# A change to a kernel

A Trainium2 kernel in raw Bass. Each change is traced through the code before it is run; then its result is given, and at the end why.

## The kernel

This version passes the check below. Parts that the changes do not touch are left out, as marked.

~~~python
import math
from contextlib import ExitStack
import concourse.bass as bass
from concourse import mybir
F32 = mybir.dt.float32
F32R = mybir.dt.float32r
BF16 = mybir.dt.bfloat16
F16 = mybir.dt.float16
I32 = mybir.dt.int32
ALU = mybir.AluOpType
ACT = mybir.ActivationFunctionType
AX = mybir.AxisListType.X
N = 1250
R = 125
T = N // R
# ... lines 16 to 20 left out
CH = [(0, 418), (418, 416), (834, 416)]
# ... lines 22 to 30 left out
    def sb(self, name, shape, dt=F32):
        return self.ctx.enter_context(self.nc.sbuf_tensor(f"{self.name}_{name}", shape, dt))
    def ps(self, name, shape, dt=F32):
        return self.ctx.enter_context(self.nc.psum_tensor(f"{self.name}_{name}", shape, dt))
    def sem(self, name):
        sem = self.ctx.enter_context(self.nc.semaphore(f"{self.name}_{name}"))
        self.sems.append(sem)
        return sem
# ... lines 39 to 41 left out
        for sem in self.sems:
# ... lines 43 to 47 left out
    def __init__(self, eng, sem, base=0):
        self.eng, self.sem, self.base, self.n = eng, sem, base, 0
# ... lines 50 to 78 left out
def stage_adjacency(nc, c, src_t, dst_t, dst_rows, table_dram, flag_dram, A, AT, at_dram):
# ... lines 80 to 82 left out
    NCH = len(CH)
    UNITS = 2 * NCH
    NG = PASSES * G
    with Stage(nc, "adj") as s:
# ... lines 87 to 112 left out
        sums = s.sb("sums", [1, 2, NG])
# ... lines 114 to 173 left out
        def _(dve):
# ... lines 175 to 196 left out
            link(dve.tensor_copy(sums[:, 0, :], pair_row[:]))
            step, now_in = 1, 0
            while step < NG:
                dve.tensor_copy(sums[:, 1 - now_in, 0:step], sums[:, now_in, 0:step])
                link(dve.tensor_tensor(sums[:, 1 - now_in, step:], sums[:, now_in, step:],
                                       sums[:, now_in, 0:NG - step], ALU.add))
                step, now_in = 2 * step, 1 - now_in
            link(dve.tensor_tensor(sums[:, now_in, :], sums[:, now_in, :], pair_row[:], ALU.subtract))
            link(dve.tensor_copy(group_reg[:, 1, :], pair_row[:]))
            link(dve.tensor_copy(group_reg[:, 2, :], sums[:, now_in, :]))
# ... lines 207 to 234 left out
            def add_up(p, g):
# ... lines 236 to 238 left out
                def add(w, done, free, u0):
                    dve.wait_ge(free, u0 + NCH)
                    for j, (c0, cn) in enumerate(CH):
                        dve.wait_ge(done, u0 + j + 1 + 1)
                        a = Af[:, bass.ds(at + w, 1), c0:c0 + cn].rearrange("p a n -> p (a n)")
# ... lines 244 to 303 left out
        def _(pe):
            def products(p, g, b):
# ... lines 306 to 309 left out
                def window(w, done, free, u0):
                    for j, (c0, cn) in enumerate(CH):
                        pe.wait_ge(free, u0 + j + 1)
                        for k in range(EG):
                            mm = pe.matmul(acc[:, w * NCH + j, 0:cn], oh_dst[:, b, k, w * R:(w + 1) * R],
                                           oh_src[:, b, k, c0:c0 + cn], start=(k == 0), stop=(k == EG - 1))
# ... lines 316 to 332 left out
            for u in range(2 * T):
                st, half = u // 2, u % 2
                if u >= 2:
                    pe.wait_ge(tr_free, u - 1)
                for j in range(5):
                    t = pe.transpose(tr[:, u % 2, j, 0:R], A[:, half * 5 + j, st * R:(st + 1) * R],
# ... lines 339 to 341 left out
        def _(act):
            for u in range(2 * T):
                st, half = u // 2, u % 2
                act.wait_ge(tr_done, u + 1)
                act.activation(AT[:, st, half * 5 * R:(half + 1) * 5 * R].rearrange("p (j r) -> p j r", r=R),
                               tr[:, u % 2, 0:5, 0:R],
                               ACT.Copy).then_inc(tr_free, 1)
# ... lines 349 to 356 left out
def rows(t, n=R):
    return slice(t * n, (t + 1) * n)
# ... lines 359 to 365 left out
def inverse_root(dve, link, y, v, r, factor=1.0):
    link(dve.reciprocal(y, r))
# ... lines 368 to 371 left out
def stage_pre(nc, c, x, w_init_t, w_qkv, norm_w, h_dram, fm, wq, rn):
    with Stage(nc, "pre") as s:
# ... lines 374 to 500 left out
        def _(act):
            act.wait_ge(w_in, 48)
            act.activation(wi[:, 0], wi_raw[:], ACT.Copy).then_inc(wi_hi, 1)
            act.wait_ge(moments, 1)
            act.activation(root[:], var[:], ACT.Sqrt).then_inc(rooted, 1)
            def high_part(t):
                act.wait_ge(turned, t + 1)
                act.activation(fm[:, 0, :, rows(t)], tp[:, t % 2, :, 0:R], ACT.Copy).then_inc(fm_hi, 1)
# ... lines 509 to 523 left out
def stage_qkv(nc, c, fm, wq, rn, q, k_, v2):
    with Stage(nc, "qkv") as s:
# ... lines 526 to 542 left out
        def _(act):
            for t in range(T):
                act.wait_ge(done, 3 * t + 1)
                act.activation(q[:, t, :], acc[:, (3 * t) % 8, :], ACT.Copy, scale=rn[:, t:t + 1]).then_inc(by_act, 1)
                act.wait_ge(done, 3 * t + 3)
                act.activation(v2[:, 0, t, :], acc[:, (3 * t + 2) % 8, :], ACT.Copy, scale=rn[:, t:t + 1])\
# ... lines 549 to 561 left out
def stage_mix(nc, c, x, q, k_, v2, mem_fm, mem_rows, w_out, b_out, out_norm_w, out):
    H, C, NM = 8, 64, 8
    with Stage(nc, "mix") as s:
# ... lines 565 to 583 left out
        qm = s.sb("qm", [R, 2, H])
        qs = s.sb("qs", [R, 2, H])
# ... lines 586 to 641 left out
        heads = lambda ap: ap.rearrange("p (h c) -> p h c", h=H)
# ... lines 643 to 662 left out
        def _(dve):
# ... lines 664 to 695 left out
            def q_cut(t):
                link(dve.tensor_reduce(qm[:, t % 2, :], heads(q[:, t, :]), AX, ALU.max))
                link(dve.tensor_tensor(heads(q[:, t, :]), heads(q[:, t, :]),
                                       qm[:, t % 2, :].unsqueeze(2).to_broadcast([R, H, C]), ALU.subtract))
                cut(q[:, t, :], kc[:, t % 2, :]).then_inc(q_less, 1)
            def q_norm(t):
# ... lines 702 to 704 left out
                link(dve.reciprocal(qs[:, t % 2, :], qs[:, t % 2, :]))
                link(dve.tensor_scalar(qs[:, t % 2, :], qs[:, t % 2, :], float(C) ** -0.5, None, ALU.mult))
                dve.tensor_tensor(heads(q[:, t, :]), heads(q[:, t, :]),
                                  qs[:, t % 2, :].unsqueeze(2).to_broadcast([R, H, C]), ALU.mult)\
# ... lines 709 to 736 left out
            link(dve.reciprocal(den[:], dp[:, :, 0]))
# ... lines 738 to 785 left out
        def _(act):
# ... lines 787 to 798 left out
            for h in range(2):
                a = act.activation(ctx[64 * h:64 * h + 64, 0, :, 64 * h:64 * h + 64],
                                   cp[64 * h:64 * h + 64, :, 64 * h:64 * h + 64], ACT.Copy)
            a.then_inc(ctx_hi, 1)
            def q_high(t):
# ... lines 804 to 806 left out
                act.activation(q2[:, t % 2, 0], qt[:, t % 2, :, 0:R], ACT.Copy).then_inc(q_hi, 1)
# ... lines 808 to 872 left out
def stage_fuse(nc, c, w_fwd, w_bwd, w_self_t, wc_dram):
    with Stage(nc, "fuse") as s:
# ... lines 875 to 893 left out
        part_of = lambda i: slice(K * (1 + i), K * (2 + i))
        own = slice(0, K)
# ... lines 896 to 933 left out
        def _(act):
            for what, l, i in all_steps():
                b = l % 2
                if what == "direction":
                    act.wait_ge(raw_in[b][i], 32 * (l // 2 + 1))
                    free(act, l, i)
                    act.activation(wx[:, 0, i], wx_raw[:, b, i], ACT.Copy).then_inc(hi_x, 1)
                elif what == "own":
# ... lines 942 to 944 left out
                    act.activation(ws[:, 0, own], ws_raw[:, b, own], ACT.Copy).then_inc(hi_self, 1)
                else:
                    for u in range(i * K, (i + 1) * K):
# ... lines 948 to 951 left out
                        act.activation(wo[:, u % 2, 0, :], acc[:, u % 4, :], ACT.Copy).then_inc(hi_o, 1)
# ... lines 953 to 994 left out
def stage_gnn(nc, c, A, AT, wc_dram, h_dram):
    CT = 2
    CN = CT * R
    C = T // CT
# ... lines 999 to 1001 left out
    with Stage(nc, "gnn") as s:
# ... lines 1003 to 1064 left out
        def _(pe):
            for u in range(6):
                i, (c0, cn) = u // 3, CH[u % 3]
                if u >= 4:
                    pe.wait_ge(deg_up, u - 3)
                for t in range(T):
                    p = pe.matmul(agg[:, u % 4].rearrange("p a n -> p (a n)")[:, 0:cn], c["ones16"][0:R, :],
                                  mats[1 + i][:, t, c0:c0 + cn], start=(t == 0), stop=(t == T - 1))
# ... lines 1073 to 1116 left out
        def _(act):
            def high_parts(l, ch):
                act.wait_ge(rows_done, l * T + max(0, (ch - 1) * CT) + 1)
                for v in range(UC):
# ... lines 1121 to 1123 left out
                    if kind == 0:
                        act.wait_ge(unit_done, l * U + u + 1)
                        act.activation(dst, agg[:, u % RING, :, 0:CN], ACT.Copy).then_inc(cat_hi, 1)
                    else:
                        act.wait_ge(mean_ready, l * (U - 2 * C) + ch * (UC - 2) + v - 1)
                        act.activation(dst, mean[:, v % 2], ACT.Copy).then_inc(cat_hi, 1)
# ... lines 1130 to 1139 left out
        def _(dve):
            link = Chain(dve, chain)
            for u in range(6):
                i, (c0, cn) = u // 3, CH[u % 3]
                dve.wait_ge(deg_done, u + 1)
                dve.tensor_scalar(rdeg[:, i, c0:c0 + cn], agg[:, u % 4].rearrange("p a n -> p (a n)")[:, 0:cn],
                                  1.0, None, ALU.max).then_inc(deg_up, 1)
            dve.wait_ge(deg_up, 6)
            link(dve.reciprocal(rdeg[:], rdeg[:]))
# ... lines 1149 to 1152 left out
            def low_parts(l, ch):
                cols = slice(ch * CN, (ch + 1) * CN)
# ... lines 1155 to 1196 left out
def stage_route(nc, c, name, terms, gate_t, gate_b, top, x_out, xn_out, fm, slot_i, weight, table, token_dram):
    NP = max_passes(top)
    NT = len(terms)
    with Stage(nc, name) as s:
# ... lines 1201 to 1314 left out
        def _(act):
            act.wait_ge(moments, 1)
            act.activation(root[:], var[:], ACT.Sqrt).then_inc(rooted, 1)
            for t in range(T):
                act.wait_ge(turned, t + 1)
                act.activation(fm[:, 0, :, rows(t)], tp[:, t % 2, :, 0:R], ACT.Copy).then_inc(fm_hi, 1)
# ... lines 1321 to 1324 left out
        def _(dve):
# ... lines 1326 to 1364 left out
            def weigh(i, kept=None):
# ... lines 1366 to 1374 left out
                link(dve.reciprocal(weight[:, i, :], sm[:]))
# ... lines 1376 to 1380 left out
            if top == 2:
# ... lines 1382 to 1386 left out
                link(dve.reciprocal(sm[:], sm[:]))
# ... lines 1388 to 1440 left out
def stage_experts(nc, c, name, top, F, func, w1, w3, w2, xn_dram, token_dram, table, y_dram):
# ... lines 1442 to 1449 left out
    with Stage(nc, name) as s:
# ... lines 1451 to 1585 left out
        def _(act):
            def split_high(b, total, used):
                act.wait_ge(raw_in[b], total)
                act.wait_ge(part_used, used)
                act.activation(wa[:, b, :, 0], wa_raw[:, b], ACT.Copy).then_inc(w_hi, 1)
                act.activation(wb[:, b, 0], wb_raw[:, b], ACT.Copy).then_inc(w_hi, 1)
            def body(i, o, j_, tiles):
                W, per = tiles * SLOT_ROWS, SLOT_TILES // tiles
                act.wait_ge(unit_done, i * (2 * NF) + 1)
                for u in range(tiles):
                    act.wait_ge(turned, i * SLOT_TILES + (u + 1) * per + 1)
                    act.activation(fm[:, 0, :, rows(u, SLOT_ROWS)],
                                   ring[:, u, :].rearrange("p (k n) -> p k n", k=K)[:, :, 0:SLOT_ROWS], ACT.Copy)\
                       .then_inc(fm_hi, per)
                for f in range(NF):
# ... lines 1601 to 1606 left out
                    act.activation(hT[:, b, 0, 0:W], hv[:, b, 0:W], ACT.Copy).then_inc(h_hi, 1)
# ... lines 1608 to 1612 left out
                act.activation(y[:, 0:tiles, :], yp[:, 0:tiles, :], ACT.Copy).then_inc(y_ready, 1)
# ... lines 1614 to 1702 left out
def stage_turn(nc, c, name, x_dram, norms, out_dram, gain, bias, fm):
    with Stage(nc, name) as s:
# ... lines 1705 to 1728 left out
        def _(sp):
            sp.dma_start(xs[:], x_dram.rearrange("(t p) d -> p t d", p=R)).then_inc(x_in, 16)
            if affine:
                with nc.allow_non_contiguous_dma(reason="two short vectors"):
# ... lines 1733 to 1749 left out
        def _(act):
# ... lines 1751 to 1753 left out
            for t in range(T):
                if affine:
                    act.wait_ge(scaled, t + 1)
                    act.activation(fm[:, 0, :, rows(t)], val[:, t % 2], ACT.Copy).then_inc(fm_hi, 1)
                else:
                    act.wait_ge(turned, t + 1)
                    act.activation(fm[:, 0, :, rows(t)], tp[:, t % 2, :, 0:R], ACT.Copy).then_inc(fm_hi, 1)
# ... lines 1761 to 1791 left out
def stage_heads(nc, c, fm, wq, wk, wv, bq, bk, bv, q2, k2, v2):
    with Stage(nc, "heads") as s:
# ... lines 1794 to 1808 left out
        NCH = len(CH)
        per = K * NCH
        units = [(i, m, ch) for i in range(2) for m in range(K) for ch in range(NCH)] + [(2, t, 0) for t in range(T)]
        first = (0, per, 2 * per, 2 * per + T)
        @block.sync
        def _(sp):
            with nc.allow_non_contiguous_dma(reason="two short vectors"):
                sp.dma_start(bqk[:, 0], by_part(bq)).then_inc(b_in, 16)
                sp.dma_start(bqk[:, 1], by_part(bk)).then_inc(b_in, 16)
            sp.dma_start(bvb[:], bv.partition_broadcast(R)).then_inc(b_in, 16)
            for i, ap in enumerate((wq, wk, wv)):
                if i:
                    sp.wait_ge(w_lo, i)
                sp.dma_start(raw[:], ap.rearrange("(k p) n -> p k n", p=128)).then_inc(raw_in[i], 16)
        @block.gpsimd
        def _(pool):
            for part in range(2):
                for blk in range(1, VB, 3):
                    pool.memset(v2[:, part, :, blk * 64:(blk + 1) * 64].bitcast(F32), 1.0 - part)
            for i in range(3):
                pool.wait_ge(raw_in[i], 16)
                if i:
                    pool.wait_ge(done, first[i])
                pool.tensor_copy(w[:, 0], raw[:]).then_inc(w_hi, 1)
            pool.drain()
        @block.tensor
        def _(pe):
            for u, (i, m, ch) in enumerate(units):
                if u == first[i]:
                    pe.wait_ge(w_lo, i + 1)
                if u >= 4:
                    pe.wait_ge(val_ready, u - 3)
                for k in range(K):
                    if i < 2:
                        c0, cn = CH[ch]
                        cols = rows(m, 128)
                        p = products3(pe, acc[:, u % 4, 0:cn], (w[:, 0, k, cols], w[:, 1, k, cols]),
                                      (fm[:, 0, k, c0:c0 + cn], fm[:, 1, k, c0:c0 + cn]), k == 0, k == K - 1)
                    else:
                        p = products3(pe, acc[0:R, u % 4, :], (fm[:, 0, k, rows(m)], fm[:, 1, k, rows(m)]),
                                      (w[:, 0, k, :], w[:, 1, k, :]), k == 0, k == K - 1)
                p.then_inc(done, 1)
        def place(u, part):
            i, m, ch = units[u]
            if i < 2:
                c0, cn = CH[ch]
                return (q2, k2)[i][:, part, m, c0:c0 + cn], val[:, 0:cn], acc[:, u % 4, 0:cn]
            pairs = lambda ap, n: ap.rearrange("p (g b c) -> p g b c", b=n, c=64)
            return (pairs(v2[:, part, m, :], 3)[:, :, 0:3:2, :], pairs(val[0:R, :], 2), pairs(acc[0:R, u % 4, :], 2))
        @block.scalar
        def _(act):
            for u in range(len(units)):
                dst, v, _ = place(u, 0)
                act.wait_ge(val_ready, u + 1)
                act.activation(dst, v, ACT.Copy).then_inc(hi_ready, 1)
        @block.vector
        def _(dve):
            def low(i):
                dve.wait_ge(w_hi, i + 1)
                dve.tensor_tensor(w[:, 1], raw[:], w[:, 0].bitcast(F32), ALU.subtract).then_inc(w_lo, 1)
            low(0)
            dve.wait_ge(b_in, 48)
            for u, (i, m, ch) in enumerate(units):
                if i and u == first[i]:
                    low(i)
                hi, v, a = place(u, 0)
                lo = place(u, 1)[0]
                dve.wait_ge(done, u + 1)
                if u:
                    dve.wait_ge(lo_ready, u)
                if i < 2:
                    d = dve.tensor_scalar(v, a, bqk[:, i, m:m + 1], (0.125, 1.0)[i], ALU.add, ALU.mult)
                else:
                    d = dve.tensor_tensor(v, a, bvb[:].rearrange("p (g b c) -> p g b c", b=2, c=64), ALU.add)
                d.then_inc(val_ready, 1)
                dve.wait_ge(val_ready, u + 1)
                dve.wait_ge(hi_ready, u + 1)
                dve.tensor_tensor(lo, v, hi.bitcast(F32), ALU.subtract).then_inc(lo_ready, 1)
            dve.wait_ge(lo_ready, len(units))
def stage_attend(nc, c, q2, k2, v2, at_dram, att):
    H = 8
    HALF = [(0, 314), (626, 312)]
    RB = 3
    with Stage(nc, "attend") as s:
        AT = s.sb("AT", [R, T, N], BF16)
# ... lines 1894 to 1899 stand in the diff
        s_done = s.sem("s_done")
        clipped = s.sem("clipped")
        exped = s.sem("exped")
        counted = s.sem("counted")
        p_hi = s.sem("p_hi")
        p_lo = s.sem("p_lo")
# ... lines 1906 to 1915 stand in the diff
        @block.tensor
        def _(pe):
            def scores(u):
                h, half, st = units[u]
                c0, w = HALF[half]
                part = slice(64 * (h % 2), 64 * (h % 2) + 64)
                if u >= RB:
                    pe.wait_ge(clipped, u - RB + 1)
                for a in range(2):
                    cols = slice(c0 + a * w, c0 + (a + 1) * w)
                    p = products3(pe, sp_[:, u % RB, a, 0:w], (k2[part, 0, h // 2, rows(st)], k2[part, 1, h // 2, rows(st)]),
                                  (q2[part, 0, h // 2, cols], q2[part, 1, h // 2, cols]), True, True)
                p.then_inc(s_done, 1)
            def values(u):
                h, half, st = units[u]
                w = HALF[half][1]
                blk = 64 * (3 * (h // 2) + h % 2)
                wh, wl = (v2[:, part, st, blk:blk + 128] for part in range(2))
                pe.wait_ge(p_lo, u + 1)
                if st == 0 and u:
                    pe.wait_ge(o_used, u // T)
                for a in range(2):
                    cols = slice(a * w, (a + 1) * w)
                    p = products3(pe, o[:, a, 0:w], (wh, wl), (p2[:, u % 2, 0, cols], p2[:, u % 2, 1, cols]),
                                  st == 0, st == T - 1)
                p.then_inc(pv_done, 1)
            for u in range(RB):
                scores(u)
            for u in range(NU):
                if u + RB < NU:
                    scores(u + RB)
                values(u)
        @block.vector
        def _(dve):
            def clip(u):
                w = HALF[units[u][1]][1]
                dve.wait_ge(s_done, u + 1)
                if u >= RB:
                    dve.wait_ge(p_lo, u - RB + 1)
                dve.tensor_scalar(two(e[:, u % RB, 0:2 * w], w), sp_[:, u % RB, :, 0:w], -5.0, 5.0, ALU.max, ALU.min)\
                   .then_inc(clipped, 1)
            def low(u):
                w = HALF[units[u][1]][1]
                dve.wait_ge(counted, u + 1)
                dve.wait_ge(p_hi, u + 1)
                if u >= 2:
# ... lines 1962 to 1986 stand in the diff
                w = HALF[units[u][1]][1]
                act.wait_ge(clipped, u + 1)
                act.activation(e[:, u % RB, 0:2 * w], e[:, u % RB, 0:2 * w], ACT.Exp).then_inc(exped, 1)
            for u in range(RB):
                exp(u)
            for u in range(NU):
                w = HALF[units[u][1]][1]
                act.wait_ge(counted, u + 1)
                if u >= 2:
                    act.wait_ge(pv_done, u - 1)
# ... lines 1997 to 2010 stand in the diff
    with Stage(nc, "tail") as s:
        h1 = s.sb("h1", [R, T, D])
        ln = s.sb("ln", [R, T, D])
        a2 = s.sb("a2", [128, 2, K, N], F32R)
        f2 = s.sb("f2", [128, 2, F, N], F32R)
        raw = s.sb("raw", [128, K, D])
        w = s.sb("w", [128, 2, K, D], F32R)
        wf1_raw = raw[:].rearrange("p k n -> p (k n)")[:, 0:K * F * 128].rearrange("p (k n) -> p k n", k=K)
        wf2_raw = raw[:, K - F:K, :]
        wf1 = w[:].rearrange("p a k n -> p a (k n)")[:, :, 0:K * F * 128].rearrange("p a (k n) -> p a k n", k=K)
        wf2 = w[:, :, K - F:K, :]
        bob = s.sb("bob", [R, D])
        b2b = s.sb("b2b", [R, D])
        gnb = s.sb("gnb", [R, D])
        bnb = s.sb("bnb", [R, D])
        gb = s.sb("gb", [128, 2, K])
        bf = s.sb("bf", [128, F])
        val = s.sb("val", [128, 2, 512])
        stats = s.sb("stats", [R, T, 6])
        mv = s.sb("mv", [R, T, 2])
        rstd, var, root = (s.sb(n, [R, T]) for n in ("rstd", "var", "root"))
        acc = s.ps("acc", [128, 4, 512])
        tp = s.ps("tp", [128, 2, K, 128])
        x_in = s.sem("x_in")
        v_in = s.sem("v_in")
        raw_in = s.sem("raw_in")
        raw2_in = s.sem("raw2_in")
        w_hi = s.sem("w_hi")
        w_lo = s.sem("w_lo")
        att_hi = s.sem("att_hi")
        att_lo = s.sem("att_lo")
        chain = s.sem("chain")
        o_done = s.sem("o_done")
        h1_ready = s.sem("h1_ready")
        moments = s.sem("moments")
        rooted = s.sem("rooted")
        ln_ready = s.sem("ln_ready")
        turned = s.sem("turned")
        scaled = s.sem("scaled")
        l_hi = s.sem("l_hi")
        l_lo = s.sem("l_lo")
        f_done = s.sem("f_done")
        f_val = s.sem("f_val")
        f_hi = s.sem("f_hi")
        f_lo = s.sem("f_lo")
        y_done = s.sem("y_done")
        h2_ready = s.sem("h2_ready")
        out_ready = s.sem("out_ready")
        stored = s.sem("stored")
        block = s.block()
        FU = F * NCH
        view = lambda ap: ap.rearrange("(k p) n -> p k n", p=128)
        @block.sync
        def _(sp):
            sp.dma_start(raw[:], view(wo)).then_inc(raw_in, 16)
            sp.dma_start(h1[:], xn_dram.rearrange("(t p) d -> p t d", p=R)).then_inc(x_in, 16)
            for dst, v in ((bob, bo), (b2b, bf2), (gnb, gn), (bnb, bn)):
                sp.dma_start(dst[:], v.partition_broadcast(R)).then_inc(v_in, 16)
            with nc.allow_non_contiguous_dma(reason="short vectors"):
                sp.dma_start(gb[:, 0], by_part(g1)).then_inc(v_in, 16)
                sp.dma_start(gb[:, 1], by_part(b1)).then_inc(v_in, 16)
                sp.dma_start(bf[:], by_part(bf1)).then_inc(v_in, 16)
            sp.wait_ge(w_lo, 1)
            sp.dma_start(wf1_raw, view(w1)).then_inc(raw2_in, 16)
            sp.dma_start(wf2_raw, view(w2)).then_inc(raw2_in, 16)
            sp.wait_ge(out_ready, 2 * T)
            sp.dma_start(out.rearrange("(t p) d -> p t d", p=R), ln[:]).then_inc(stored, 16)
            sp.wait_ge(stored, 16)
        @block.gpsimd
        def _(pool):
            pool.wait_ge(raw_in, 16)
            pool.tensor_copy(w[:, 0], raw[:]).then_inc(w_hi, 1)
            pool.wait_ge(raw2_in, 32)
            pool.wait_ge(o_done, T)
            pool.tensor_copy(wf1[:, 0], wf1_raw)
            pool.tensor_copy(wf2[:, 0], wf2_raw).then_inc(w_hi, 1)
            pool.wait_ge(w_hi, 2)
        @block.tensor
        def _(pe):
            pe.wait_ge(w_lo, 1)
# ... lines 2091 to 2108 left out
            for u in range(FU):
                m, (c0, cn) = u // NCH, CH[u % NCH]
                if u >= 4:
                    pe.wait_ge(f_val, u - 3)
                for k in range(K):
                    cols = rows(m, 128)
                    p = products3(pe, acc[:, u % 4, 0:cn], (wf1[:, 0, k, cols], wf1[:, 1, k, cols]),
                                  (a2[:, 0, k, c0:c0 + cn], a2[:, 1, k, c0:c0 + cn]), k == 0, k == K - 1)
# ... lines 2117 to 2126 left out
        def _(act):
            for k in range(K):
                act.activation(a2[:, 0, k, :], att[:, k, :], ACT.Copy).then_inc(att_hi, 1)
            act.wait_ge(moments, 1)
            act.activation(root[:], var[:], ACT.Sqrt).then_inc(rooted, 1)
            for t in range(T):
                act.wait_ge(scaled, t + 1)
                act.activation(a2[:, 0, :, rows(t)], val[:, t % 2, 0:K * R].rearrange("p (k n) -> p k n", k=K),
                               ACT.Copy).then_inc(l_hi, 1)
            for u in range(FU):
                m, (c0, cn) = u // NCH, CH[u % NCH]
# ... lines 2138 to 2144 left out
                act.activation(f2[:, 0, m, c0:c0 + cn], val[:, u % 2, 0:cn], ACT.Copy).then_inc(f_hi, 1)
# ... lines 2146 to 2148 left out
        def _(dve):
# ... lines 2150 to 2161 left out
            for k in range(K):
                dve.wait_ge(att_hi, k + 1)
                dve.tensor_tensor(a2[:, 1, k, :], att[:, k, :], a2[:, 0, k, :].bitcast(F32), ALU.subtract).then_inc(att_lo, 1)
# ... lines 2165 to 2189 left out
            for u in range(FU):
                m, (c0, cn) = u // NCH, CH[u % NCH]
                dve.wait_ge(f_hi, u + 1)
                dve.tensor_tensor(f2[:, 1, m, c0:c0 + cn], val[:, u % 2, 0:cn], f2[:, 0, m, c0:c0 + cn].bitcast(F32),
# ... lines 2194 to 2209 left out
def stage_qkv_biased(nc, c, fm, w_dram, b_dram, q, k_, vx):
    with Stage(nc, "qkvb") as s:
# ... lines 2212 to 2257 left out
        def _(act):
            for t in range(T):
                act.wait_ge(used, 2 * T + t + 1)
                act.activation(heads(vx[:, 0, t, :])[:, :, 0:64], heads(val[:, t % 2, :]), ACT.Copy).then_inc(v_hi, 1)
# ... lines 2262 to 2281 left out
def stage_features(nc, c, q, k_, vx, out):
    H, C = 8, 64
    ALPHA = 20.0
    PI = 3.141592653589793
    with Stage(nc, "feat") as s:
# ... lines 2287 to 2289 left out
        ss, nrm, inv, root = (s.sb(n, [R, 2, T, H]) for n in ("ss", "nrm", "inv", "root"))
        power = s.sb("power", [R, T, H])
        half_pi = s.sb("half_pi", [R, 1])
        cs = s.sb("cs", [R, 2, 2, D])
        f = s.sb("f", [R, 2, H, 2, C])
        f2 = s.sb("f2", [R, 2, 2, H, 2 * C], F32R)
        kv = s.sb("kv", [128, H, VX])
        kv2 = s.sb("kv2", [128, 2, H, VX], F32R)
        qT = s.sb("qT", [128, 2, 2, H, R], F32R)
        z = s.sb("z", [R, 2, H])
# ... lines 2300 to 2330 left out
        heads = lambda ap: ap.rearrange("p (h c) -> p h c", h=H)
        wide = lambda ap: ap.unsqueeze(2).to_broadcast([R, H, C])
# ... lines 2333 to 2366 left out
        def _(act):
# ... lines 2368 to 2389 left out
            def high(n):
# ... lines 2391 to 2393 left out
                act.activation(f2[:, n % 2, 0], f[:, n % 2].rearrange("p h i c -> p h (i c)"), ACT.Copy).then_inc(f_hi, 1)
# ... lines 2395 to 2401 left out
            act.activation(kv2[:, 0], kv[:], ACT.Copy).then_inc(kv_hi, 1)
            for t in range(T):
                if t + 1 < T:
                    angles(T + t + 1)
                for g in range(2):
# ... lines 2407 to 2409 left out
                    act.activation(qT[:, t % 2, 0, 4 * g:4 * g + 4, :], tp[:, g, :, 0:R], ACT.Copy).then_inc(t_hi, 1)
        @block.vector
        def _(dve):
# ... lines 2413 to 2459 left out
            for t in range(T):
# ... lines 2461 to 2469 left out
                link(dve.reciprocal(z[:, b, :], z[:, b, :]))
# ... lines 2471 to 2475 left out
        def _(pe):
            for n in range(T):
                pe.wait_ge(f_lo, n + 1)
                for h in range(H):
# ... lines 2480 to 2498 left out
            for t in range(T):
# ... lines 2500 to 2505 left out
                for h in range(H):
# ... lines 2507 to 2509 left out
def stage_rows_out(nc, c, name, fm, FK, w_dram, b_dram, out):
    with Stage(nc, name) as s:
# ... lines 2512 to 2535 left out
        def _(act):
            act.wait_ge(w_in, 16 * loads)
            act.activation(w[:, 0], raw[:], ACT.Copy).then_inc(w_hi, 1)
# ... lines 2539 to 2561 left out
def stage_gelu_hidden(nc, c, fm, w_dram, g2):
    F = 2
    NCH = len(CH)
    U = F * NCH
    with Stage(nc, "shid") as s:
# ... lines 2567 to 2582 left out
        def _(pe):
            pe.wait_ge(w_lo, 1)
            for u in range(U):
                m, (c0, cn) = u // NCH, CH[u % NCH]
                if u >= 4:
                    pe.wait_ge(val_ready, u - 3)
                for k in range(K):
                    cols = rows(m, 128)
                    p = products3(pe, acc[:, u % 4, 0:cn], (w[:, 0, k, cols], w[:, 1, k, cols]),
                                  (fm[:, 0, k, c0:c0 + cn], fm[:, 1, k, c0:c0 + cn]), k == 0, k == K - 1)
                p.then_inc(done, 1)
        @block.scalar
        def _(act):
            act.wait_ge(w_in, 16)
            act.activation(w[:, 0], raw[:], ACT.Copy).then_inc(w_hi, 1)
            for u in range(U):
                m, (c0, cn) = u // NCH, CH[u % NCH]
# ... lines 2600 to 2604 left out
                act.activation(g2[:, 0, m, c0:c0 + cn], val[:, u % 2, 0:cn], ACT.Copy).then_inc(g_hi, 1)
        @block.vector
        def _(dve):
            dve.wait_ge(w_hi, 1)
            dve.tensor_tensor(w[:, 1], raw[:], w[:, 0].bitcast(F32), ALU.subtract).then_inc(w_lo, 1)
            for u in range(U):
                m, (c0, cn) = u // NCH, CH[u % NCH]
                dve.wait_ge(g_hi, u + 1)
                dve.tensor_tensor(g2[:, 1, m, c0:c0 + cn], val[:, u % 2, 0:cn], g2[:, 0, m, c0:c0 + cn].bitcast(F32),
                                  ALU.subtract).then_inc(g_lo, 1)
            dve.wait_ge(g_lo, U)
def build(nc, a, out):
# ... lines 2617 to 2626 left out
    with ExitStack() as ctx:
        c = constants(nc, ctx)
        def sb(stack, name, shape, dt=F32, side=None):
            return stack.enter_context(nc.sbuf_tensor(name, shape, dt, side=side))
# ... lines 2631 to 2679 left out
        att = sb(right, "att", [128, K, N], side="right")
        stage_attend(nc, c, q2, k2, v2, at_dram, att)
        left.close()
        stage_att_out(nc, c, att, xn2, g["Wo"], g["bo"], g["g1"], g["b1"], g["W1"], g["bf1"], g["W2"], g["bf2"],
# ... lines 2684 to 2728 left out
~~~

## The check

Each version is built for the chip and then run in the instruction-level simulator with its race detector on. The run must end, and the outputs must be finite and agree with the reference within bounds. A version can fail by a data race, a semaphore race, a deadlock, NaN or inf, wrong values, a read of memory that it has not written, or a refusal by the build. The simulator fills memory that was never written with NaN and refuses most reads of bytes that still belong to an earlier tile.

## Change 1, to the kernel above

~~~diff
--- before.py
+++ after.py
@@ -1894,6 +1894,7 @@
         e = s.sb("e", [R, RB, 628])
         p2 = s.sb("p2", [R, 2, 2, 628], F32R)
         rz = s.sb("rz", [128, 2, 314])
+        ob = s.sb("ob", [128, 2, 314])
         sp_ = s.ps("s", [R, RB, 2, 512])
         o = s.ps("o", [128, 2, 512])
         at_in = s.sem("at_in")
@@ -1906,10 +1907,15 @@
         pv_done = s.sem("pv_done")
         inverted = s.sem("inverted")
         o_used = s.sem("o_used")
+        divided = s.sem("divided")
         block = s.block()
         units = [(h, half, st) for h in range(H) for half in range(2) for st in range(T)]
         NU = len(units)
         two = lambda ap, w: ap.rearrange("p (a n) -> p a n", a=2)
+        def place(n):
+            h, half, _ = units[n * T]
+            mine, sums = (slice(0, 64), slice(64, 128)) if h % 2 == 0 else (slice(64, 128), slice(0, 64))
+            return mine, sums, *HALF[half]
         @block.sync
         def _(sp):
             sp.dma_start(AT[:], at_dram).then_inc(at_in, 16)
@@ -1962,25 +1968,22 @@
                     dve.wait_ge(pv_done, u - 1)
                 dve.tensor_tensor(p2[:, u % 2, 1, 0:2 * w], e[:, u % RB, 0:2 * w], p2[:, u % 2, 0, 0:2 * w].bitcast(F32),
                                   ALU.subtract).then_inc(p_lo, 1)
-            def divide(u):
-                h, half, _ = units[u]
-                c0, w = HALF[half]
-                mine, sums = (slice(0, 64), slice(64, 128)) if h % 2 == 0 else (slice(64, 128), slice(0, 64))
-                n = u // T
-                dve.wait_ge(pv_done, u + 1)
-                dve.reciprocal(rz[mine, :, 0:w], o[sums, :, 0:w]).then_inc(inverted, 1)
-                dve.wait_ge(inverted, n + 1)
-                dve.tensor_tensor(two(att[mine, h // 2, c0:c0 + 2 * w], w), o[mine, :, 0:w], rz[mine, :, 0:w], ALU.mult)\
-                   .then_inc(o_used, 1)
+            def invert(n, a):
+                mine, sums, _, w = place(n)
+                dve.wait_ge(o_used, n + 1)
+                if n:
+                    dve.wait_ge(divided, n)
+                dve.reciprocal(rz[mine, a, 0:w], ob[sums, a, 0:w]).then_inc(inverted, 1)
             for u in range(RB):
                 clip(u)
             for u in range(NU):
                 low(u)
                 if u + RB < NU:
                     clip(u + RB)
-                if u % T == T - 1:
-                    divide(u)
-            dve.wait_ge(o_used, 2 * H)
+                if u >= T and u % T in (0, 3):
+                    invert(u // T - 1, (u % T) // 3)
+            for a in range(2):
+                invert(NU // T - 1, a)
         @block.scalar
         def _(act):
             def exp(u):
@@ -1997,14 +2000,31 @@
                 act.activation(p2[:, u % 2, 0, 0:2 * w], e[:, u % RB, 0:2 * w], ACT.Copy).then_inc(p_hi, 1)
                 if u + RB < NU:
                     exp(u + RB)
+                if u % T == T - 1:
+                    n = u // T
+                    act.wait_ge(pv_done, u + 1)
+                    if n:
+                        act.wait_ge(divided, n)
+                    act.activation(ob[:, :, 0:w], o[:, :, 0:w], ACT.Copy).then_inc(o_used, 1)
         @block.gpsimd
         def _(pool):
+            def divide(n, u):
+                mine, _, c0, w = place(n)
+                pool.wait_ge(counted, u + 1)
+                pool.wait_ge(inverted, 2 * (n + 1))
+                h = units[n * T][0]
+                pool.tensor_tensor(two(att[mine, h // 2, c0:c0 + 2 * w], w), ob[mine, :, 0:w], rz[mine, :, 0:w], ALU.mult)\
+                    .then_inc(divided, 1)
+                pool.wait_ge(divided, n + 1)
             pool.wait_ge(at_in, 16)
             for u, (h, half, st) in enumerate(units):
                 c0, w = HALF[half]
                 pool.wait_ge(exped, u + 1)
                 pool.tensor_tensor(e[:, u % RB, 0:2 * w], e[:, u % RB, 0:2 * w], AT[:, st, c0:c0 + 2 * w], ALU.mult)\
                     .then_inc(counted, 1)
+                if u >= T and u % T == T // 2:
+                    divide(u // T - 1, u)
+            divide(NU // T - 1, NU - 1)
 def stage_att_out(nc, c, att, xn_dram, wo, bo, g1, b1, w1, bf1, w2, bf2, gn, bn, out):
     F = 2
     NCH = len(CH)
~~~

### Trace

1. The hunks in order.
 - New SBUF tile `ob` [128, 2, 314] F32.
 - New semaphore `divided`; new helper `place(n)` gives `mine, sums, c0, w` for group n (ten units of one head and half).
 - DVE: `divide(u)` and the closing `dve.wait_ge(o_used, 2 * H)` go. `invert(n, a)` reads `ob[sums, a]`, writes `rz[mine, a]`, and increments `inverted`, at u % 10 of 0 and 3 in the next group, with two calls at the end.
 - ACT: at u % 10 == 9 copies PSUM `o` to `ob` and increments `o_used`.
 - Pool: `divide(n, u)` multiplies `ob[mine]` by `rz[mine]` into `att` and increments `divided`, at u % 10 == 5 of the next group and once at the end.

2. Does `ob` fit? It adds 2*314*4 = 2512 bytes. With K = 4 and D = 512 the attend stage sums to: `AT` 25000, `e` 7536, `p2` 10048, `rz` 2512, `ob` 2512, `att` 20000, `q2` and `k2` 40000 each, `v2` 2*10*768*4 = 61440. Total 209048, plus constants. The Trainium skill puts usable SBUF at about 208 KiB, so the margin is about 3,800 before constants. The already passing heads stage needs `q2`, `k2`, `v2` 141440, `fm` 40000, `raw` 8192, `w` 16384, `bvb` 2048, `val` about 2048, `bqk` 32: 210144, beside the same constants. That is 1096 bytes above the new attend total. Lines in `build` between the two are left out; nothing printed makes attend overflow.

3. PSUM: `s` takes 3*2 banks and `o` takes 2, all eight, unchanged. ACT now reads the `o` banks. Could PE be writing them? The copy follows `act.wait_ge(pv_done, u + 1)`; at u = 9 the value 10 is the last product of group 0, attached to its last matmul. PE's next write to `o`, `values(10)`, follows `pe.wait_ge(o_used, u // T)` = 1, which only that copy gives. At u = 150 it waits 15, the copy of group 14. PE works in the `s` banks meanwhile, so no bank is shared.

4. Operands. ACT Copy reads [128, 2, w] from PSUM into SBUF fp32. DVE's reciprocal has one input, 64 partitions, moving 64..127 to 0..63 or back, as the removed reciprocal did from `o`. Pool's multiply reads `ob` and `rz` and writes `att`, all SBUF, all on `mine`; no GpSimd operand is in PSUM, which the Trainium skill forbids. Shapes: `two(att[...2*w], w)` is [64, 2, w], matching both inputs. The reciprocal is [64, w] on both sides.

5. Who writes `ob` before its first read, and at which width? ACT's `w` is set at the top of its loop body; `exp`'s own `w` is local. At u = 9 the half is 0, w = 314; at u = 19, w = 312. `place(0)` gives 314, `place(1)` gives 312. All 128 partitions of `o` are written, since the stationary slice is `blk:blk + 128`. DVE waits `o_used` n + 1 first. Initialised and matching.

6. Is `ob` overwritten too early? The copy of group n follows `act.wait_ge(divided, n)`. At u = 19 that is 1, given by Pool's divide(0), which itself waited `inverted` 2, so both DVE reads are finished as well as Pool's. For n = 15 it waits 15. All three readers are covered by one chain.

7. Is `rz` overwritten too early? `invert(n, a)` waits `divided` n before writing; Pool's read of group n-1 is done then. The two calls write separate `a` columns. Pool waits `inverted` 2 * (n + 1): 2 for n = 0, 16 for n = 7, 32 for n = 15. DVE has made exactly two increments per group and cannot begin the next group's before `divided` n + 1, so the count cannot be met by a wrong increment.

8. Can the engines block each other? Around the first boundary:
 - ACT u = 9: `exp(12)` needs `clipped` 13, from DVE's clip(12), after low(9). clip(12) needs `s_done` 13, which PE issues before values(9).
 - values(9) needs `p_lo` 10 from low(9), already issued; `pv_done` reaches 10 and ACT copies.
 - PE u = 10: scores(13) needs `clipped` 11, met. values(10) needs `p_lo` 11 and `o_used` 1.
 - DVE u = 10: low(10), clip(13), then invert(0, 0) on `o_used` 1. Neither needs Pool's divide.
 - DVE u = 13: low(13) needs `counted` 14, which Pool gives in its trip 13, before its block at 15. Then invert(0, 1).
 - Pool u = 15: `exped` 16 came from ACT trip 12; divide(0, 15) finds `inverted` 2 after DVE trip 13.
 
 Does DVE trip 13 depend on anything after Pool trip 15? clip(16) needs `s_done` 17 from PE's scores(16), needing `clipped` 14 and the earlier values(12). No Pool product beyond trip 13 enters. ACT's `divided` 1 at u = 19 is far behind. The cycle does not form.

9. The tail: ACT u = 159 waits `pv_done` 160 and `divided` 15 (Pool trip 155), copies, and gives `o_used` 16. DVE inverts twice, `inverted` 32. Pool divides and waits `divided` 16. The removed DVE wait guarded `att` before the stage ended; Pool's last wait now does so. Every semaphore's last increment has a waiter: `o_used` at DVE, `inverted` and `divided` at Pool, `counted` at Pool and DVE, `pv_done` at ACT. Clearing code is left out.

10. Other waits removed: DVE's `pv_done` u + 1 and `inverted` n + 1. low(u) still has its own `pv_done` u - 1 for the `p2` slot, so that reuse does not lean on the removed `pv_done` wait. Pool's divide touches no `e`, so its neighbours on that queue share no bytes with it.

11. Values: for even h, `mine` is partitions 0..63 and `sums` 64..127, as before; group n maps through `units[n * T]` to the same `h // 2`, `c0` and `w`. Calls cover n = 0..14 in the loop and 15 after it, both `a` each time: `(u % T) // 3` is 0 and 1. The same quotient results.

12. No failure was met. The riskiest new access is ACT's overwrite of `ob` while two engines read it, closed by `act.wait_ge(divided, n)` through Pool's `inverted` wait. The remaining doubt is the SBUF margin, which hangs on unseen allocations. The forecast is a pass.

Verdict before the run: it passes the check (chance of passing: 90 in 100).

### Result

The version passed the check.

## Why change 1 passed

A near version failed with a data race:

~~~text
RaceCondition: Serialization hazard (Pool instruction with Q7 core 4 reading SBUF partitions 64-79 then Pool instruction with Q7 core 0 reading SBUF partitions 64-79): the earlier instruction is Pool instruction #415 and engine Pool is only synchronized with Pool instructions through #413 when the current instruction issues; two Q7 cores both reading, or both writing, the same 16 SBUF partitions at the same time can corrupt data and hang the Pool engine (seen on trn2 hardware). Make the Pool engine wait for the earlier instruction's completion before it issues the current one.
Earlier instruction:
[cut]
~~~

From that version to this one:

~~~diff
--- before.py
+++ after.py
@@ -2009,10 +2009,12 @@
         @block.gpsimd
         def _(pool):
-            def divide(n):
+            def divide(n, u):
                 mine, _, c0, w = place(n)
+                pool.wait_ge(counted, u + 1)
                 pool.wait_ge(inverted, 2 * (n + 1))
                 h = units[n * T][0]
                 pool.tensor_tensor(two(att[mine, h // 2, c0:c0 + 2 * w], w), ob[mine, :, 0:w], rz[mine, :, 0:w], ALU.mult)\
                     .then_inc(divided, 1)
+                pool.wait_ge(divided, n + 1)
             pool.wait_ge(at_in, 16)
             for u, (h, half, st) in enumerate(units):
@@ -2022,7 +2024,6 @@
                     .then_inc(counted, 1)
                 if u >= T and u % T == T // 2:
-                    divide(u // T - 1)
-            divide(NU // T - 1)
-            pool.wait_ge(divided, 2 * H)
+                    divide(u // T - 1, u)
+            divide(NU // T - 1, NU - 1)
 def stage_att_out(nc, c, att, xn_dram, wo, bo, g1, b1, w1, bf1, w2, bf2, gn, bn, out):
     F = 2
~~~

The riskiest place is the new Pool multiply, not a buffer handshake. `place` gives `mine` = partitions 64 to 127 for odd `h`. Pool's cores are counted from the operand's start partition, so in `divide` core 0 then reads partitions 64-79. The mask multiply on `e[:, u % RB, 0:2 * w]` starts at partition 0, so its core 4 reads the same 64-79. The Trainium skill says consecutive Pool instructions are not a barrier between Q7 cores, and the message adds that two cores both reading, or both writing, the same 16 partitions at the same time is a hazard; it names partitions, not shared bytes.

Two lines close it. `pool.wait_ge(counted, u + 1)` holds `divide` until the mask multiply just issued has completed. `pool.wait_ge(divided, n + 1)` holds the next mask multiply until `divide` has completed.

The near version lacked both. It waited on `inverted` before each `divide` multiply and on `divided` only once, after the loop. Its message names core 4 on 64-79, then core 0 on 64-79, with Pool synchronized only through #413 when #415 was the earlier instruction. That is likely a mask multiply followed by an odd-`h` `divide`, the first at u = 35 (n = 2). For even `h` both operands start at partition 0, so the cores agree. The reverse order, `divide` then mask multiply, was not reported; what it would do without its wait is not run. The pass says nothing of a chip run.

The trace in hindsight. The forecast was reached without the decisive risk. Steps 6 to 8 soundly close the `ob` and `rz` reuse and the waiting cycle; their counts recompute (`inverted` 2, 16, 32), as does step 9's `divided` 15 at Pool trip 155. Step 10 came nearest, with "share no bytes with it". That is true, but the rule concerns cores on the same partitions. `pool.wait_ge(counted, u + 1)` was never asked why it is there, step 9 explained the wait after `divide` only as the guard of `att` at the end of the stage, and step 12 ranked another access riskiest. Step 2 rested on left-out allocations and on values of K and D that are not printed; its sums 209048 and 210144 add up, and the pass settles that space suffices. Step 9 leaves the clearing code unseen; the pass settles that in the simulator.

To carry over. When a compute instruction is moved onto Pool with an operand starting at another partition than its Pool neighbours, map cores to partitions from each start. Check for a completion wait on both sides, even where no bytes are shared.
